# A change to a kernel

A Trainium2 kernel in raw Bass. Each change is traced through the code before it is run; then its result is given, and at the end why.

## The inputs

From the reference program:

~~~python
kernel_name = 'mk_xattn_ffn_d1_seqx_r4_a8d2b6'
~~~

The reference program's inputs, by name, type and shape:

~~~text
x: float32 [16, 256, 256]
ctx_1024: float32 [16, 77, 256]
L0_xattn_w_q: float32 [256, 256]
L0_xattn_b_q: float32 [256]
L0_xattn_w_k: float32 [256, 256]
L0_xattn_b_k: float32 [256]
L0_xattn_w_v: float32 [256, 256]
L0_xattn_b_v: float32 [256]
L0_xattn_w_o: float32 [256, 256]
L0_xattn_b_o: float32 [256]
L0_ffn_router_w: float32 [256, 8]
L0_ffn_gate_w: float32 [8, 256, 1024]
L0_ffn_up_w: float32 [8, 256, 1024]
L0_ffn_down_w: float32 [8, 1024, 256]
~~~

## The kernel

This version passes the check below. Parts that the changes do not touch are left out, as marked.

~~~python
from contextlib import ExitStack
import numpy as np
import concourse.bass as bass
from concourse import mybir
from concourse.alu_op_type import AluOpType as ALU
F32 = mybir.dt.float32
F16 = mybir.dt.float16
I32 = mybir.dt.int32
U32 = mybir.dt.uint32
ACT = mybir.ActivationFunctionType
AX = mybir.AxisListType
P = 128
B, S, D = 16, 256, 256
KS = 77
H, DK = 16, 16
E, F = 8, 1024
T = B * S
KC = D // P
NT = S // P
FC = F // P
HG = 4
UNITS = NT * H // HG
VW = DK + 1
EPS = 1e-5
WS = 32.0
S_SCALE = 1.0 / (WS * WS * 4.0)
H_DOWN = 1.0 / 256.0
TS = 256
TILE = P
LEAST = 4
PAD = LEAST * TILE
TILES = 2 * T // TILE + LEAST * E
REGION = T + PAD
RW = D + E + 1
WCOLS = 3 * KC * F
PIECE = 512
PIECES = WCOLS // PIECE
EARLY_AT = (2, 5)
FIRST_WEIGHTS = (1, 2, 0)
PIECES_AT = (0, 2, 4, 6, 8, 10, 12)
FIRST_AT = (0, 3, 6, 9, 12)
PREPARING = 3
AHEAD = 3
HELD_FROM = 11
STEPS = 2
FS = FC // STEPS
RSQRT_SEED = 0x5F3759DF
LN_STEPS = 1 + 3 + 9 + 1
SHORT = 2
LOW_ON_ACT = (0, 1, 2, 3, 4, 5, 6)
ROUTE = 3
STAGES = 6
SCATTER = NT * 16
HEADS = P // DK
SPREAD = HEADS * 16
BY_SP = 4
class At:
    def __init__(self, plus, reg=None, times=0):
        self.plus, self.reg, self.times = plus, reg, times
    def __add__(self, n):
        return At(self.plus + n, self.reg, self.times)
    def __sub__(self, n):
        return self + (-n)
    def value(self, per, k=0):
        n = per * self.plus + k
        return n if self.reg is None else self.reg * (per * self.times) + n
def after(eng, sem, value):
    if not isinstance(value, int) or value > 0:
        eng.wait_ge(sem, value)
def apart(eng, passed):
    eng.sem_inc(passed, 1)
def build(nc, x, ctx_t, w_q, b_q, w_k, b_k, w_v, b_v, w_o, b_o, router_w, gate_w, up_w, down_w, out):
    rows_dram = nc.dram_tensor("expert_rows", (E * REGION, RW), F32, kind="Internal").ap()
    x_tiles = x.rearrange("(b t p) d -> b p t d", t=NT, p=P)
    out_tiles = out[0:T, :].rearrange("(b t p) d -> b p t d", t=NT, p=P)
    with ExitStack() as stack:
        def sb(name, shape, dt=F32):
            return stack.enter_context(nc.sbuf_tensor(name, shape, dt))
        def bank(name):
            return stack.enter_context(nc.psum_tensor(name, [P, 512], F32))
        def sem(name):
            return stack.enter_context(nc.semaphore(name))
        ident = sb("ident", [P, P])
        ident16 = sb("ident16", [P, P], F16)
        before = sb("before", [P, P], F16)
# ... lines 86 to 101 left out
        bk32 = sb("bk32", [P, KC])
# ... lines 103 to 108 left out
        xin = sb("xin", [P, NT, D])
        xn = sb("xn", [P, NT, D])
        ln_stats = sb("ln_stats", [P, 2 * NT, 6])
        ln_mv = sb("ln_mv", [P, 2 * NT, 2])
# ... lines 113 to 119 left out
        q_lo = sb("q_lo", [P, 2, KC, S], F16)
        cx = sb("cx", [P, KC, KS])
        cx_hi = sb("cx_hi", [P, KC, KS], F16)
        cx_lo = sb("cx_lo", [P, KC, KS], F16)
        k_full = sb("k_full", [P, KC, KS])
        v_full = sb("v_full", [KS, D])
        k_parts = sb("k_parts", [P, 2, KC, KS], F16)
        k_diag = sb("k_diag", [P, 2, 2, KC, P // DK, KS], F16)
        v_parts = sb("v_parts", [KS, 2, 2, H, VW], F16)
        row_max = sb("row_max", [P, 2, HG])
        probs = sb("probs", [P, 2, HG, KS])
        pt_hi = sb("pt_hi", [KS, 2, HG * P], F16)
        pt_lo = sb("pt_lo", [KS, 2, HG * P], F16)
        inv_sum = sb("inv_sum", [P, H])
        att = sb("att", [P, NT, D])
# ... lines 135 to 180 left out
        ps_probs = [banks[2], banks[3]]
        ps_att, ps_a, ps_r, ps_c = banks[4:8]
        ps_logits = ps_r[:, 0:NT * E].rearrange("p (t e) -> p t e", t=NT)
        ps_ranks = [ps_r[:, (NT + n) * E:(NT + n + 1) * E] for n in range(NT + 1)]
# ... lines 185 to 203 left out
        cx_in = sem("cx_in")
        xn_ready = sem("xn_ready")
        xt_turned = sem("xt_turned")
        xt_hi_ready = sem("xt_hi_ready")
        xt_lo_ready = sem("xt_lo_ready")
# ... lines 209 to 212 left out
        cx_lo_ready = sem("cx_lo_ready")
        kv_made = sem("kv_made")
        kv_full = sem("kv_full")
        k_part = sem("k_part")
        v_part = sem("v_part")
        kd_ready = sem("kd_ready")
        kd_clear = sem("kd_clear")
        zero_set = sem("zero_set")
        k_first = sem("k_first")
        s_made = sem("s_made")
        max_ready = sem("max_ready")
# ... lines 224 to 285 left out
        def load_expert(eng, e):
            for m, w in enumerate((gate_w, up_w)):
                eng.dma_start(e_stage[:, m * KC * F:(m + 1) * KC * F].rearrange("p (c f) -> p c f", c=KC),
                              w[bass.ds(e, 1), :, :].rearrange("a (c p) f -> p (a c) f", p=P)).then_inc(e_in, 16)
            eng.dma_start(e_stage[:, 2 * KC * F:].rearrange("p (c d) -> p c d", c=FC),
                          down_w[bass.ds(e, 1), :, :].rearrange("a (c p) d -> p (a c) d", p=P)).then_inc(e_in, 16)
        def load_piece(eng, e, n, ready):
            m, k = divmod(n, PIECES // 3)
            cols = slice(n * PIECE, (n + 1) * PIECE)
            if m < 2:
                c, half = divmod(k, F // PIECE)
                eng.dma_start(e_stage[:, cols], (gate_w, up_w)[m][e, c * P:(c + 1) * P, half * PIECE:(half + 1) * PIECE]).then_inc(ready, 16)
            else:
                down_rows = PIECE // D * P
                eng.dma_start(e_stage[:, cols].rearrange("p (c d) -> p c d", d=D),
                              down_w[e, k * down_rows:(k + 1) * down_rows, :].rearrange("(c p) d -> p c d", p=P)).then_inc(ready, 16)
        def load_tile(eng, at):
            rows16 = rows_dram.bitcast(F16)
            eng.dma_start_transpose(raw[:], rows16[at, 0:2 * D]).then_inc(raw_in, 16)
            eng.dma_start(raw_tail[:], rows_dram[at, D:RW]).then_inc(tail_landed, 16)
        def landed(eng, j, plus=0):
            for half in scattered:
                after(eng, half, j.value(SCATTER, plus))
        def rows_at(j):
            return j.plus % 2 + (2 if j.reg is None and j.plus >= B - 2 else 0)
        def spread_key(eng, par, h):
            own = slice(h * DK, (h + 1) * DK)
            eng.dma_start(k_diag[own, par, :, :, h, :], k_parts[own]).then_inc(kd_ready, 16)
        def batches(eng, body, last_rounds):
            for first in range(STAGES):
                body(*[At(first - stage) if first >= stage else None for stage in range(STAGES)])
            with eng.Fori(0, (B - STAGES) // 2) as k:
                for odd in range(2):
                    body(*[At(STAGES + odd - stage, k, 2) for stage in range(STAGES)])
            for first in range(B, B + 2):
                body(*[At(first - stage) if first - stage < B else None for stage in range(STAGES)])
            last_rounds(At(B - 1), At(B - 2), At(B - 3))
        def early_pieces(n):
            first, end = EARLY_AT
            per = PIECES // (end - first)
            if n and n.reg is None and first <= n.plus < end:
                return range((n.plus - first) * per, (n.plus - first + 1) * per)
            return ()
        def is_first(j):
            return bool(j) and j.reg is None and j.plus == 0
        def ps_v(j):
            return ps_r[0:KS, 0:D] if is_first(j) else ps_a[0:KS, KC * KS:KC * KS + D]
        def ps_x(j):
            return ps_c if is_first(j) else ps_a
        def unit(c, b, a, u):
            at, v = (c, u + UNITS) if u < 0 else (b, u) if u < UNITS else (a, u - UNITS)
            return (at, v) if at else None
        def low_done(eng, i, u):
            back, v = divmod(u, UNITS)
            on_act = v in LOW_ON_ACT
            done = [w for w in range(v + 1) if (w in LOW_ON_ACT) == on_act]
            per = len(LOW_ON_ACT) if on_act else UNITS - len(LOW_ON_ACT)
            after(eng, lo_by_act if on_act else lo_by_dve, i.value(per, per * back + len(done)))
        def of_act(u):
            return len([w for w in LOW_ON_ACT if w <= u])
        def pieces_at(e, j, s):
            at, n = (PIECES_AT, j * STEPS + s) if e else (FIRST_AT, (j - AHEAD + 1) * STEPS + s)
            return range(at[n], at[n + 1])
        def tile_count(eng, e):
            least = LEAST if e else AHEAD + 2
            return eng.value_load(tiles_i[0:1, e:e + 1], min_val=least, max_val=T // TILE)
        @block.sync
        def _(sp):
            weights = (w_q, w_k, w_v, w_o)
            def load_weight(n):
                sp.dma_start(w_stage[:, n, :, :], weights[n].rearrange("(c p) e -> p c e", p=P)).then_inc(w_in[n], 16)
            sp.dma_start(xin[:], x_tiles[0]).then_inc(x_in, 16)
            sp.dma_start(cx[:], ctx_t[0].rearrange("(c p) k -> p c k", p=P)).then_inc(cx_in, 16)
            for n in FIRST_WEIGHTS:
                load_weight(n)
            sp.dma_start(bq[:], b_q).then_inc(r_in, 16)
            sp.dma_start(bk[:], b_k).then_inc(r_in, 16)
            sp.dma_start(bv[:], b_v.partition_broadcast(KS)).then_inc(r_in, 16)
            sp.dma_start(bo[:], b_o.partition_broadcast(1)).then_inc(r_in, 16)
            sp.dma_start(r_stage[:], router_w.rearrange("(c p) e -> p c e", p=P)).then_inc(r_in, 16)
            load_weight(3)
            sp.dma_start(xres[:], x_tiles[0]).then_inc(xres_in, 16)
            def load_a(j):
                after(sp, xn_ready, j.value(NT))
                sp.dma_start(xin[:], x_tiles[bass.ds(j.value(1), 1)].rearrange("a p t d -> p (a t) d")).then_inc(x_in, 16)
                after(sp, cx_lo_ready, j.value(1))
                sp.dma_start(cx[:], ctx_t[bass.ds(j.value(1), 1)].rearrange("a (c p) k -> p (a c) k", p=P)).then_inc(cx_in, 16)
            def store_c(j):
                after(sp, x2_ready, j.value(1, 1))
                sp.dma_start(out_tiles[bass.ds(j.value(1), 1)].rearrange("a p t d -> p (a t) d"), x2[:]).then_inc(x2_out, 16)
            def load_c(j):
                after(sp, x2_ready, j.value(1))
                sp.dma_start(xres[:], x_tiles[bass.ds(j.value(1), 1)].rearrange("a p t d -> p (a t) d")).then_inc(xres_in, 16)
            def spread_keys(j, heads=range(HEADS)):
                after(sp, k_part, j.value(2, 2))
                apart(sp, passed)
                after(sp, s_made, j.value(UNITS, -UNITS))
                apart(sp, passed)
                for h in heads:
                    spread_key(sp, j.plus % 2, h)
            def round_of(j):
                load_a(j)
                spread_keys(j - 1)
                store_c(j - 3)
                load_c(j - 2)
# ... lines 391 to 402 left out
            def load_second(chunks):
                for n in chunks:
                    after(sp, e1_in, 16 * n)
                    load_piece(sp, 1, n, e1_in)
            def load_rows(g):
                after(sp, raw_free, g)
                load_tile(sp, slice(g * TILE, (g + 1) * TILE))
# ... lines 410 to 424 left out
            def pad_expert(e):
                at = sp.value_load(pad_i[0:1, e:e + 1], min_val=0, max_val=E * REGION - PAD)
                sp.dma_start(rows_dram[bass.ds(at, PAD), :].rearrange("(s p) w -> p s w", p=P),
                             pads[:]).then_inc(pad_out, 16)
# ... lines 429 to 458 left out
        def _(pe):
            def three(dst, a_hi, a_lo, b_hi, b_lo, chunks, ends=True):
                for c in range(chunks):
                    pe.matmul(dst, a_hi(c), b_hi(c), start=c == 0, stop=False)
                    pe.matmul(dst, a_hi(c), b_lo(c), start=False, stop=False)
                    mm = pe.matmul(dst, a_lo(c), b_hi(c), start=False, stop=ends and c == chunks - 1)
                return mm
            def first_use(j, sem, value):
                if j.reg is None and j.plus == 0:
                    pe.wait_ge(sem, value)
            def turn_x(j):
                after(pe, xn_ready, j.value(NT, NT))
                if not is_first(j):
                    after(pe, kv_full, j.value(KC + 1, KC + 1))
                for t in range(NT):
                    for c in range(KC):
                        mm = pe.transpose(ps_x(j)[:, c * S + t * P:c * S + (t + 1) * P], xn[:, t, c * P:(c + 1) * P], ident[:])
                mm.then_inc(xt_turned, 1)
            def project_k(j):
                after(pe, cx_lo_ready, j.value(1, 1))
                after(pe, q_lo_ready, j.value(KC))
                after(pe, kv_full, j.value(KC + 1))
                first_use(j, w_lo_ready, 1)
                for m in range(KC):
                    mm = three(ps_a[:, m * KS:(m + 1) * KS],
                          lambda c: w_hi[:, 1, c, m * P:(m + 1) * P], lambda c: w_lo[:, 1, c, m * P:(m + 1) * P],
                          lambda c: cx_hi[:, c, :], lambda c: cx_lo[:, c, :], KC)
                if is_first(j):
                    mm.then_inc(k_first, 1)
            def project_v(j):
                first_use(j, w_lo_ready, 2)
                three(ps_v(j), lambda c: cx_hi[:, c, :], lambda c: cx_lo[:, c, :],
                      lambda c: w_hi[:, 2, c, :], lambda c: w_lo[:, 2, c, :], KC).then_inc(kv_made, 1)
            def project_q(j):
                after(pe, xt_lo_ready, j.value(1, 1))
                first_use(j, w_lo_ready, 3)
                for m in range(KC):
                    mm = three(ps_x(j)[:, m * S:(m + 1) * S],
                               lambda c: w_hi[:, 0, c, m * P:(m + 1) * P], lambda c: w_lo[:, 0, c, m * P:(m + 1) * P],
                               lambda c: xt_hi[:, c, :], lambda c: xt_lo[:, c, :], KC)
                mm.then_inc(q_made, 1)
            def score(i, par, u):
                t, v = divmod(u, UNITS // NT)
                m, half = divmod(v, 2)
                if u == 0:
                    after(pe, q_lo_ready, i.value(KC, KC))
                    after(pe, kd_ready, i.value(SPREAD, SPREAD))
                after(pe, shifted, i.value(UNITS, u - 1))
                keys = [k_diag[:, par, l, m, half * HG:(half + 1) * HG, :].rearrange("p h k -> p (h k)") for l in range(2)]
                three(ps_score[u % 2][:, 0:HG * KS],
                      lambda c: q_hi[:, par, m, t * P:(t + 1) * P], lambda c: q_lo[:, par, m, t * P:(t + 1) * P],
                      lambda c: keys[0], lambda c: keys[1], 1).then_inc(s_made, 1)
            def turn_probs(i, u):
                after(pe, exp_ready, i.value(UNITS, u + 1))
                low_done(pe, i, u - 2)
                for h in range(HG):
                    mm = pe.matmul(ps_probs[u % 2][0:KS, h * P:(h + 1) * P], probs[:, u % 2, h, :], ident[:], is_transpose=True,
                                   start=h == 0, stop=h == HG - 1)
                mm.then_inc(p_turned, 1)
            def take_high(i, u):
                after(pe, pt_hi_ready, i.value(UNITS, u + 1))
                pe.matmul(ps_probs[u % 2][0:KS, :], minus16[0:KS, 0:KS], pt_hi[:, u % 2, :],
                          start=False, stop=True, skip_group_check=True).then_inc(p_rest, 1)
            def weigh_values(i, par, u):
# ... lines 523 to 534 left out
            def turn_att(j):
                after(pe, att_ready, j.value(NT, NT))
                after(pe, x2_ready, j.value(1))
                for t in range(NT):
                    for c in range(KC):
                        mm = pe.transpose(ps_c[:, c * S + t * P:c * S + (t + 1) * P], att[:, t, c * P:(c + 1) * P], ident[:])
                mm.then_inc(at_turned, 1)
            def project_o(j):
                after(pe, at_lo_ready, j.value(1, 1))
                first_use(j, w_lo_ready, 4)
                first_use(j, bo_ready, 5)
                for t in range(NT):
                    mm = three(ps_c[:, t * D:(t + 1) * D],
                               lambda c: at_hi[:, c, t * P:(t + 1) * P], lambda c: at_lo[:, c, t * P:(t + 1) * P],
                               lambda c: w_hi[:, 3, c, :], lambda c: w_lo[:, 3, c, :], KC, False)
                    mm = pe.matmul(ps_c[:, t * D:(t + 1) * D], row_ones[:], bo_parts[:], start=False, stop=True)
                mm.then_inc(o_made, 1)
            def turn_x2(r, par):
                after(pe, row_ready, r.value(2, 2))
                after(pe, slots_ready, r.value(1))
                parts = rows[:, par, :, 0:D].bitcast(F16)
                for c in range(KC):
                    for l in range(2):
                        for t in range(NT):
                            mm = pe.transpose(ps_x2t[:, c, l, t * P:(t + 1) * P],
                                              parts[:, t, l * D + c * P:l * D + (c + 1) * P], ident16[:])
                mm.then_inc(x2_turned, 1)
            def router(r):
                after(pe, x2t_ready, r.value(1, 1))
                first_use(r, w_lo_ready, 5)
                for t in range(NT):
                    mm = three(ps_logits[:, t, :],
                               lambda c: x2t[:, c, 0, t * P:(t + 1) * P], lambda c: x2t[:, c, 1, t * P:(t + 1) * P],
                               lambda c: r_hi[:, c, :], lambda c: r_lo[:, c, :], KC)
                mm.then_inc(logits_made, 1)
            def ranks(r):
                after(pe, both_ready, r.value(1, 1))
                pe.matmul(ps_ranks[0], before[:], both16[:, 0, :], start=True, stop=True)
                pe.matmul(ps_ranks[1], before[:], both16[:, 1, :], start=True, stop=False)
                pe.matmul(ps_ranks[1], ones16[:], both16[:, 0, :], start=False, stop=True)
                pe.matmul(ps_ranks[2], ones16[:], both16[:, 0, :], start=True, stop=False)
                pe.matmul(ps_ranks[2], ones16[:], both16[:, 1, :], start=False, stop=True).then_inc(ranks_made, 1)
            pe.wait_ge(const_ready, 9)
            def body(n, a, b, c, r, z):
                extra = {0: [(z, ranks)],
                         1: [(not is_first(a) and a, turn_x), (c, turn_att)],
                         2: [(a, project_q)],
                         3: [(c, project_o)],
                         4: [(r, lambda r: turn_x2(r, rows_at(r)))],
                         5: [(r, router)],
                         7: [(n, project_k), (is_first(n) and n, turn_x), (n, project_v)]}
                for u in range(UNITS):
                    if at := unit(c, b, a, u + 2):
                        score(at[0], at[0].plus % 2, at[1])
                    if at := unit(c, b, a, u - 2):
                        weigh_values(at[0], at[0].plus % 2, at[1])
                    if (at := unit(c, b, a, u - 1)) and at[1] in LOW_ON_ACT:
                        take_high(*at)
                    if b:
                        turn_probs(b, u)
                    for at, stage in extra.get(u, []):
                        if at:
                            stage(at)
            def gate_up(g, parity, s, part=range(FS)):
                if s == 0 and part[0] == 0:
                    pe.wait_ge(xg_ready, g + 1)
                for k in part:
                    f = s * FS + k
                    for m, dst in ((0, ps_gate[s]), (1, ps_up[s])):
                        at = lambda c: m * KC * F + c * F + f * P
                        mm = three(dst[:, k * TILE:(k + 1) * TILE],
                                   lambda c: e_hi[:, parity, at(c):at(c) + P], lambda c: e_lo[:, parity, at(c):at(c) + P],
                                   lambda c: xg[:, c, :], lambda c: xg[:, KC + c, :], KC)
                if part[-1] == FS - 1:
                    mm.then_inc(gu_made, 1)
            def down(g, parity, s, back=0, part=range(FS)):
                pe.wait_ge(h_lo_ready, g * STEPS + (s + 1 - back * STEPS))
                if s == 0 and part[0] == 0:
                    after(pe, y_ready, g)
                for k in part:
                    f = s * FS + k
                    at = 2 * KC * F + f * D
                    pe.matmul(ps_y[:, 0:D], h_hi[:, f, :], e_hi[:, parity, at:at + D], start=f == 0, stop=False)
                    pe.matmul(ps_y[:, 0:D], h_hi[:, f, :], e_lo[:, parity, at:at + D], start=False, stop=False)
                    mm = pe.matmul(ps_y[:, 0:D], h_lo[:, f, :], e_hi[:, parity, at:at + D], start=False, stop=f == FC - 1)
                if s == STEPS - 1 and part[-1] == FS - 1:
                    mm.then_inc(y_made, 1)
            def tile(g, parity, parity_before, follows):
                gate_up(g, parity, 0)
                if follows:
                    down(g, parity_before, 1, 1)
                gate_up(g, parity, 1)
                down(g, parity, 0)
# ... lines 628 to 663 left out
            counts += [tile_count(pe, e) for e in range(E // 2, E)]
            rest = pe.value_load(rest_i[:], min_val=LEAST - 1, max_val=T // TILE - 1)
            first = 0
            for e in range(E):
                parity, last = e % 2, e == E - 1
                pe.wait_ge(e_lo_ready, (e + 1) * PIECES)
                tile(first if e else AHEAD, parity, 1 - parity, e > 0)
                with pe.Fori(1 if e else AHEAD + 1, rest if last else counts[e]) as j:
                    tile(pe.snap(first + j), parity, parity, True)
                if last:
                    tile(pe.snap(first + rest), parity, parity, True)
                first = pe.snap(first + counts[e])
            down(first, parity, 1, 1)
        @block.scalar
        def _(act):
            def split_weight(n):
                act.wait_ge(w_in[n], 16)
                act.activation(w_hi[:, n, :, :], w_stage[:, n, :, :], ACT.Copy, scale=WS).then_inc(w_hi_ready, 1)
            def split_later():
                split_weight(3)
                act.wait_ge(r_in, 80)
                act.activation(r_hi[:], r_stage[:], ACT.Copy, scale=WS).then_inc(w_hi_ready, 1)
                act.wait_ge(bias_ready, 6)
            def clear_keys(par):
                act.wait_ge(zero_set, 1)
                act.activation(k_diag[:, par].rearrange("p l c h k -> p (l c h k)"),
                               zero[:].broadcast_to([P, 2 * KC * HEADS * KS]), ACT.Copy).then_inc(kd_clear, 1)
            def spread_half():
                act.wait_ge(kd_clear, 1)
                act.wait_ge(k_part, 2)
                for h in range(BY_SP, HEADS):
                    spread_key(act, 0, h)
            clear_keys(0)
            for n in FIRST_WEIGHTS:
                split_weight(n)
            def split_x(j):
                after(act, xt_turned, j.value(1, 1))
                after(act, q_made, j.value(1))
                act.activation(xt_hi[:].rearrange("p c s -> p (c s)"), ps_x(j)[:], ACT.Copy).then_inc(xt_hi_ready, 1)
            def split_q(j, par):
                after(act, q_made, j.value(1, 1))
                after(act, s_made, j.value(UNITS, -UNITS))
                for m in range(KC):
                    act.activation(q_hi[:, par, m, :], ps_x(j)[:, m * S:(m + 1) * S], ACT.Identity,
                                   bias=bq32[:, m:m + 1]).then_inc(q_hi_ready, 1)
            def exponentials(i, u):
                after(act, shifted, i.value(UNITS, u + 1))
                act.activation(probs[:, u % 2, :, :], probs[:, u % 2, :, :], ACT.Exp, scale=S_SCALE).then_inc(exp_ready, 1)
            def split_probs(i, u):
                after(act, p_turned, i.value(UNITS, u + 1))
                after(act, pv_made, i.value(UNITS, u - 1))
                act.activation(pt_hi[:, u % 2, :], ps_probs[u % 2][0:KS, :], ACT.Copy).then_inc(pt_hi_ready, 1)
            def split_att(j):
                after(act, at_turned, j.value(1, 1))
                after(act, o_made, j.value(1))
                act.activation(at_hi[:].rearrange("p c s -> p (c s)"), ps_c[:], ACT.Copy).then_inc(at_hi_ready, 1)
            def copy_x2(r):
                after(act, x2_turned, r.value(1, 1))
                act.activation(x2t[:].rearrange("p c l s -> p (c l s)"), ps_x2t[:].rearrange("p c l s -> p (c l s)"),
                               ACT.Copy).then_inc(x2t_ready, 1)
            def split_weights(e, parity, n):
                cols = slice(n * PIECE, (n + 1) * PIECE)
                act.activation(e_hi[:, parity, cols], e_stage[:, cols], ACT.Copy, scale=WS).then_inc(e_hi_ready, 1)
            def router_exp(r):
                after(act, shift_ready, r.value(1, 1))
                act.activation(expl[:], expl[:], ACT.Exp, scale=1.0 / WS).then_inc(expl_ready, 1)
            def low_probs(i, u):
                after(act, p_rest, i.value(len(LOW_ON_ACT), of_act(u)))
                act.activation(pt_lo[:, u % 2, :], ps_probs[u % 2][0:KS, :], ACT.Copy).then_inc(lo_by_act, 1)
            def norm(j, which, src, dst, used, per, ready, m):
                after(act, ln, m.value(LN_STEPS, LN_STEPS))
                after(act, used, j.value(per))
                for t in range(NT):
                    at = which * NT + t
                    act.activation(dst[:, t, :], src[:, t, :], ACT.Identity, bias=ln_bias[:, at:at + 1],
                                   scale=ln_rstd[:, at:at + 1]).then_inc(ready, 1)
            def body(n, a, b, c, r, z):
                m = a or (r and r + 3)
                first = is_first(a)
                second = a and a.reg is None and a.plus == 1
                extra = {0: [(a and not second, lambda _: norm(a, 0, xin, xn, xt_turned, 1, xn_ready, m)),
                             (first, lambda _: split_x(a)), (first, lambda _: spread_half())],
                         1: [(not first and a, split_x), (c, split_att)],
                         2: [(r, lambda j: norm(j, 1, x2, x2n, row_ready, 2, x2n_ready, m))],
                         3: [(a, lambda j: split_q(j, j.plus % 2)), (first, lambda _: split_later()), (first, lambda _: clear_keys(1)),
                             (first, lambda _: norm(n, 0, xin, xn, xt_turned, 1, xn_ready, n))],
                         4: [(r, copy_x2)],
                         7: [(r, router_exp)]}
                for u in range(UNITS):
                    if (at := unit(c, b, a, u - 1)) and at[1] in LOW_ON_ACT:
                        low_probs(*at)
                    if at := unit(c, b, a, u + 1):
                        exponentials(*at)
                    if b:
                        split_probs(b, u)
                    for at, stage in extra.get(u, []):
                        if at:
                            stage(at)
            def silu(g, s):
                act.wait_ge(gu_made, g * STEPS + (s + 1))
                act.activation(g_act[:, s, :], ps_gate[s][:], ACT.Silu, scale=1.0 / WS).then_inc(silu_ready, 1)
            def high_h(g, s):
                act.wait_ge(h_ready, g * STEPS + (s + 1))
                act.activation(h_hi[:, s * FS:(s + 1) * FS, :].rearrange("p f t -> p (f t)"), h_full[:, s, :],
                               ACT.Copy).then_inc(h_hi_ready, 1)
            def silu_step(g, s):
                silu(g, s)
                high_h(g, s)
            def fetch(k, function):
                after(act, seeded, k)
                act.activation(seed[:], ident[0:1, 0:1], function).then_inc(seeded, 1)
            def last_rounds(c, r, z):
                norm(r, 1, x2, x2n, row_ready, 2, x2n_ready, c + 2)
                fetch(0, ACT.Silu)
                silu(0, 0)
                split_att(c)
                high_h(0, 0)
                copy_x2(r)
                fetch(1, ACT.Exp)
                router_exp(r)
                silu(0, 1)
                norm(c, 1, x2, x2n, row_ready, 2, x2n_ready, c + 3)
                high_h(0, 1)
                silu_step(1, 0)
                copy_x2(c)
                fetch(2, ACT.Exp)
# ... lines 790 to 799 left out
            for e in range(E):
                n = tile_count(act, e)
                prepare = (PREPARING if e else AHEAD + 1) if e + 1 < E else 0
                def follow(pieces):
                    for piece in pieces if e + 2 < E else ():
                        act.wait_ge(e_lo_ready, (e + 1) * PIECES + piece + 1)
                        load_piece(act, e + 2, piece, piece_in)
                split = ()
                for j in range(0 if e else AHEAD, prepare):
                    for s in range(STEPS):
# ... lines 810 to 813 left out
                        for piece in split:
                            if e and piece == 0:
                                act.wait_ge(piece_in, 16 * (PIECES * (e - 1) + FIRST_AT[2]))
                            if e == 1 and piece == FIRST_AT[2]:
                                act.wait_ge(late_in, 16 * (PIECES - FIRST_AT[2]))
                            split_weights(e + 1, 1 - e % 2, piece)
                        if not e:
                            follow(pieces_at(e, j - 1, s))
                if e:
# ... lines 823 to 829 left out
        def _(dve):
            def twos(ap):
                return ap.unsqueeze(2)
            def low_weight(k, n):
                dve.wait_ge(w_hi_ready, k)
                dve.scalar_tensor_tensor(w_lo[:, n, :, :].rearrange("p c e -> p (c e)"),
                                         w_stage[:, n, :, :].rearrange("p c e -> p (c e)"), WS,
                                         w_hi[:, n, :, :].rearrange("p c e -> p (c e)"), ALU.mult, ALU.subtract).then_inc(w_lo_ready, 1)
            def prepare():
                dve.memset(ln_mv[:], 0.0).then_inc(bias_ready, 1)
                dve.memset(bo_parts[:], 0.0).then_inc(bo_ready, 1)
                dve.memset(row_ones[:], WS).then_inc(bo_ready, 1)
                dve.wait_ge(bias_ready, 1)
            def prepare_first(n0):
# ... lines 844 to 848 left out
                dve.wait_ge(r_in, 80)
                for full, scaled in ((bq, bq32), (bk, bk32), (bv, bv32)):
                    dve.tensor_scalar(scaled[:], full[:], WS, None, ALU.mult).then_inc(bias_ready, 1)
                dve.tensor_scalar(bo_wide[:], bo[:], WS, None, ALU.mult).then_inc(bo_ready, 1)
                dve.wait_ge(bias_ready, 6)
                full_k(n0)
                low_x(n0)
            def prepare_later():
                dve.wait_ge(bo_ready, 3)
                dve.tensor_copy(bo_parts[0:1, :], bo_wide[:]).then_inc(bo_ready, 1)
                dve.wait_ge(bo_ready, 4)
                dve.tensor_tensor(bo_parts[2 * DK:2 * DK + 1, :], bo_wide[:], bo_parts[0:1, :], ALU.subtract).then_inc(bo_ready, 1)
                low_weight(4, 3)
                dve.wait_ge(w_hi_ready, 5)
                dve.scalar_tensor_tensor(r_lo[:], r_stage[:], WS, r_hi[:], ALU.mult, ALU.subtract).then_inc(w_lo_ready, 1)
            def sum_x(j, which, src, come, per, ready):
                after(dve, come, j.value(per, per))
                for t in range(NT):
                    ins = dve.bn_stats(ln_stats[:, which * NT + t, :], src[:, t, :])
                ins.then_inc(ready, 1)
            def statistics(m, n, c):
                cols = slice(0 if n else NT, 2 * NT if c else NT)
                var, tmp, rstd, bias, mv = ln_var[:, cols], ln_tmp[:, cols], ln_rstd[:, cols], ln_bias[:, cols], ln_mv[:, cols, :]
                done = 0
                def step(ins):
                    nonlocal done
                    ins.then_inc(ln, 1)
                    done += 1
                def settle():
                    after(dve, ln, m.value(LN_STEPS, done))
                if n:
                    after(dve, x_summed, n.value(1, 1))
                if c:
                    after(dve, x2_summed, c.value(1, 1))
                apart(dve, passed)
                for at in range(2 * NT)[cols]:
                    ins = dve.bn_aggr(ln_mv[:, at, :], ln_stats[:, at, :])
                step(ins)
                yield
                settle()
                step(dve.tensor_scalar(var, mv[:, :, 1], EPS, None, ALU.add))
                yield
                settle()
                step(dve.tensor_scalar(tmp.bitcast(I32), var.bitcast(I32), 1, None, ALU.logical_shift_right))
                yield
                settle()
                if n:
                    after(dve, xn_ready, n.value(NT))
                if c:
                    after(dve, x2n_ready, c.value(NT))
                step(dve.tensor_scalar(rstd.bitcast(I32), tmp.bitcast(I32), -1.0, float(RSQRT_SEED), ALU.mult, ALU.add))
                for _ in range(3):
                    yield
                    settle()
                    step(dve.tensor_tensor(tmp, rstd, rstd, ALU.mult))
                    yield
                    settle()
                    step(dve.scalar_tensor_tensor(tmp, tmp, -0.5, var, ALU.mult, ALU.mult))
                    yield
                    settle()
                    step(dve.scalar_tensor_tensor(rstd, tmp, 1.5, rstd, ALU.add, ALU.mult))
                yield
                settle()
                step(dve.scalar_tensor_tensor(bias, mv[:, :, 0], -1.0, rstd, ALU.mult, ALU.mult))
                assert done == LN_STEPS
            def low_x(j):
                after(dve, xt_hi_ready, j.value(1, 1))
                dve.tensor_tensor(xt_lo[:].rearrange("p c s -> p (c s)"), ps_x(j)[:], xt_hi[:].rearrange("p c s -> p (c s)"),
                                  ALU.subtract).then_inc(xt_lo_ready, 1)
            def full_k(j):
                if is_first(j):
                    dve.wait_ge(k_first, 1)
                after(dve, k_part, j.value(2))
                for m in range(KC):
                    dve.tensor_scalar(k_full[:, m, :], ps_a[:, m * KS:(m + 1) * KS], bk32[:, m:m + 1], None,
                                      ALU.add).then_inc(kv_full, 1)
            def full_kv(j):
                after(dve, kv_made, j.value(1, 1))
                if not is_first(j):
                    full_k(j)
                after(dve, v_part, j.value(2))
                dve.tensor_tensor(v_full[:], ps_v(j), bv32[:], ALU.add).then_inc(kv_full, 1)
            def high_rows(r, par):
                after(dve, x2n_ready, r.value(NT, NT))
                if par < 2:
                    landed(dve, r, -SCATTER)
                dve.tensor_copy(rows[:, par, :, 0:D].bitcast(F16)[:, :, 0:D], x2n[:]).then_inc(row_hi_ready, 1)
            def low_q(j, par):
                after(dve, q_hi_ready, j.value(KC, KC))
                for m in range(KC):
                    dve.scalar_tensor_tensor(q_lo[:, par, m, :], ps_x(j)[:, m * S:(m + 1) * S], bq32[:, m:m + 1],
                                             q_hi[:, par, m, :], ALU.add, ALU.subtract).then_inc(q_lo_ready, 1)
            def scores(u):
                return ps_score[u % 2][:, 0:HG * KS].rearrange("p (h k) -> p h k", h=HG)
            def maximum(i, u):
                after(dve, s_made, i.value(UNITS, u + 1))
                dve.tensor_reduce(row_max[:, u % 2, :], scores(u), AX.X, ALU.max).then_inc(max_ready, 1)
            def shift(i, u):
                after(dve, max_ready, i.value(UNITS, u + 1))
                after(dve, p_turned, i.value(UNITS, u - 1))
                dve.tensor_tensor(probs[:, u % 2, :, :], scores(u), twos(row_max[:, u % 2, :]).broadcast_to([P, HG, KS]),
                                  ALU.subtract).then_inc(shifted, 1)
            def low_probs(i, u):
                after(dve, pt_hi_ready, i.value(UNITS, u + 1))
                dve.tensor_tensor(pt_lo[:, u % 2, :], ps_probs[u % 2][0:KS, :], pt_hi[:, u % 2, :],
                                  ALU.subtract).then_inc(lo_by_dve, 1)
            def normalize(i, t):
                heads = ps_att[:, 0:H * VW].rearrange("p (h w) -> p h w", h=H)
                after(dve, pv_made, i.value(UNITS, (t + 1) * UNITS // NT))
                dve.reciprocal(inv_sum[:], heads[:, :, DK]).then_inc(inv_ready, 1)
                after(dve, inv_ready, i.value(NT, t + 1))
                after(dve, at_turned, i.value(1))
                dve.tensor_tensor(att[:, t, :].rearrange("p (h w) -> p h w", h=H), heads[:, :, 0:DK],
                                  twos(inv_sum[:]).broadcast_to([P, H, DK]), ALU.mult).then_inc(att_ready, 1)
            def low_att(j):
                after(dve, at_hi_ready, j.value(1, 1))
                dve.tensor_tensor(at_lo[:].rearrange("p c s -> p (c s)"), ps_c[:], at_hi[:].rearrange("p c s -> p (c s)"),
                                  ALU.subtract).then_inc(at_lo_ready, 1)
            def residual(j):
                after(dve, o_made, j.value(1, 1))
                after(dve, xres_in, j.value(16, 16))
                after(dve, x2_out, j.value(16))
                after(dve, x2n_ready, j.value(NT))
                dve.scalar_tensor_tensor(x2[:].rearrange("p t d -> p (t d)"), ps_c[:], 1.0 / (WS * WS),
                                         xres[:].rearrange("p t d -> p (t d)"), ALU.mult, ALU.add).then_inc(x2_ready, 1)
            def wide(ap):
                return ap.unsqueeze(2).broadcast_to([P, NT, E])
            def route_top(r):
                done = 0
                def step(ins):
                    nonlocal done
                    ins.then_inc(route, 1)
                    done += 1
                def settle():
                    after(dve, route, r.value(ROUTE, done))
# ... lines 984 to 1005 left out
                def step(ins):
                    nonlocal done
                    ins.then_inc(route_w, 1)
                    done += 1
# ... lines 1010 to 1021 left out
            def take_slots(r, par):
                after(dve, ranks_made, r.value(1, 1))
                done = 0
                if r.reg is None and r.plus == HELD_FROM:
                    dve.tensor_scalar(next_row[:, 0:1], next_row[:, 0:1], float(AHEAD * TILE), None, ALU.max).then_inc(first_held, 1)
                    dve.wait_ge(first_held, 1)
                def step(ins):
                    nonlocal done
                    ins.then_inc(route_s, 1)
                    done += 1
                def settle():
                    after(dve, route_s, r.value(4, done))
# ... lines 1034 to 1046 left out
            def low_weights(e, parity, n):
                cols = slice(n * PIECE, (n + 1) * PIECE)
                dve.wait_ge(e_hi_ready, e * PIECES + (n + 1))
                dve.scalar_tensor_tensor(e_lo[:, parity, cols], e_stage[:, cols], WS, e_hi[:, parity, cols],
                                         ALU.mult, ALU.subtract).then_inc(e_lo_ready, 1)
            def body(n, a, b, c, r, z):
                m = n or (c and c + 3)
                under_way = []
                def between():
                    for chain in under_way:
                        next(chain, None)
                def finish(chain):
                    for _ in chain:
                        pass
                def start(chain):
                    under_way.append(chain)
                if n and not b:
                    filling(n, a)
                    return
                weights_chain = combine_weights(z, z.plus % 2) if z else None
                slots_chain = take_slots(z, z.plus % 2) if z else None
                inner = {2: [(a, low_x)],
                         3: [(n, lambda j: sum_x(j, 0, xin, x_in, 16, x_summed)),
                             (r, lambda j: high_rows(j, rows_at(j)))],
                         4: [(c, residual)]}
# ... lines 1072 to 1081 left out
                for u in range(UNITS):
# ... lines 1083 to 1086 left out
                    if following:
                        maximum(*following)
                        between()
                    if (at := unit(c, b, a, u - 1)) and at[1] not in LOW_ON_ACT:
                        low_probs(*at)
                        between()
# ... lines 1093 to 1105 left out
            def filling(n, a):
                if not a:
                    prepare()
                    sum_x(n, 0, xin, x_in, 16, x_summed)
                    for _ in statistics(n, n, None):
                        pass
                    prepare_first(n)
                    return
                full_kv(a)
                sum_x(n, 0, xin, x_in, 16, x_summed)
                for k, _ in enumerate(statistics(n, n, None)):
                    if k == LN_STEPS // 2:
# ... lines 1118 to 1124 left out
                def step(ins):
                    nonlocal done
                    ins.then_inc(counted, 1)
                    done += 1
                    dve.wait_ge(counted, done)
# ... lines 1130 to 1137 left out
            def take_rows(g):
                dve.wait_ge(raw_in, g * 16 + 16)
                after(dve, gu_made, g * STEPS)
                dve.tensor_copy(xg[:], raw[:]).then_inc(xg_ready, 1)
                dve.wait_ge(tail_landed, g * 16 + 16)
                after(dve, tail_kept, g)
                dve.tensor_copy(tail_in[:], raw_tail[:]).then_inc(raw_free, 1)
            def keep_tail(g):
                dve.wait_ge(raw_free, g + 1)
                after(dve, meta_ready, g * 2)
                dve.tensor_copy(tail[:], tail_in[:]).then_inc(tail_kept, 1)
            def finish(g, e, y_to=y_sb, tok_to=tok_row, used=None):
                if used is None:
                    dve.wait_ge(added, g * 16)
                dve.wait_ge(tail_kept, g)
                dve.tensor_copy(tok_to[:], tail[:, E:E + 1].bitcast(U32)).then_inc(meta_ready, 1)
                dve.tensor_copy(w_row[:], tail[:, e:e + 1]).then_inc(meta_ready, 1)
                dve.wait_ge(meta_ready, g * 2)
                dve.wait_ge(y_made, g)
                dve.tensor_scalar(y_to[:], ps_y[:, 0:D], w_row[:], 8.0 / WS, ALU.mult, ALU.mult).then_inc(y_ready, 1)
            def combine(g, s):
                dve.wait_ge(silu_ready, g * STEPS + (s + 1))
                dve.scalar_tensor_tensor(h_full[:, s, :], ps_up[s][:], H_DOWN, g_act[:, s, :],
                                         ALU.mult, ALU.mult).then_inc(h_ready, 1)
            def low_h(g, s):
                dve.wait_ge(h_hi_ready, g * STEPS + (s + 1))
                dve.tensor_tensor(h_lo[:, s * FS:(s + 1) * FS, :].rearrange("p f t -> p (f t)"), h_full[:, s, :],
                                  h_hi[:, s * FS:(s + 1) * FS, :].rearrange("p f t -> p (f t)"), ALU.subtract).then_inc(h_lo_ready, 1)
            def tile(g, e, e_before, goes_on, pieces=((), ())):
                combine(g, 0)
                if e_before is not None:
                    finish(g, e_before)
                low_h(g, 0)
# ... lines 1171 to 1180 left out
                def run(*chains):
                    left = list(chains)
                    while left:
                        left = [chain for chain in left if next(chain, False) is None]
# ... lines 1185 to 1251 left out
        def _(pool):
# ... lines 1253 to 1275 left out
            def write_pads():
                pool.wait_ge(const_ready, 9)
                pool.wait_ge(ones_set, 4)
                pool.dma_start(rows_dram[0:AHEAD * TILE, :].rearrange("(s p) w -> p s w", p=P), pads[:, 0:AHEAD, :]).then_inc(pad_ahead, 16)
                pool.dma_start(out[T:T + TS, :].rearrange("(s p) d -> p s d", p=P), pads[:, 0:TS // P, 0:D]).then_inc(added, 16)
# ... lines 1281 to 1295 left out
            def split_cx(j):
                after(pool, cx_in, j.value(16, 16))
                after(pool, kv_made, j.value(1))
                apart(pool, passed)
                pool.tensor_copy(cx_hi[:], cx[:]).then_inc(cx_hi_ready, 1)
                after(pool, cx_hi_ready, j.value(1, 1))
                pool.tensor_tensor(cx_lo[:], cx[:], cx_hi[:], ALU.subtract).then_inc(cx_lo_ready, 1)
            def split_kv(j, par):
                after(pool, kv_full, j.value(KC + 1, KC if is_first(j) else KC + 1))
                after(pool, kd_ready, j.value(SPREAD))
                apart(pool, passed)
                pool.tensor_copy(k_parts[:, 0, :, :], k_full[:]).then_inc(k_part, 1)
                after(pool, k_part, j.value(2, 1))
                pool.tensor_tensor(k_parts[:, 1, :, :], k_full[:], k_parts[:, 0, :, :], ALU.subtract).then_inc(k_part, 1)
                if is_first(j):
                    pool.wait_ge(kv_full, KC + 1)
                after(pool, pv_made, j.value(UNITS, -UNITS))
                v_heads = v_full[:].rearrange("k (h w) -> k h w", h=H)
# ... lines 1314 to 1332 left out
            def scatter(r, par, apart_by, part=range(2 * NT)):
                if r.reg is None and r.plus == 0:
                    pool.wait_ge(pad_ahead, 16)
                after(pool, row_ready, r.value(2, 2))
# ... lines 1337 to 1347 left out
            def body(n, a, b, c, r, z):
# ... lines 1349 to 1352 left out
                if n:
                    split_cx(n)
                if not a:
                    if n:
                        write_pads()
# ... lines 1358 to 1361 left out
            def add(g, y_from=y_sb, tok_from=tok_row):
                pool.wait_ge(added, g * 16 + 16)
                pool.wait_ge(y_ready, g + 1)
                apart(pool, passed)
                pool.indirect_dma_start(out, bass.IndirectOffsetOnAxis(tok_from[:], 0),
                                        y_from[:], None, compute_op=ALU.add).then_inc(added, 16)
            def last_rounds(c, r, z):
                make_rows(r, rows_at(r))
                scatter(z, rows_at(z), 2)
                make_rows(c, rows_at(c))
                scatter(r, rows_at(r), 2)
                scatter(c, rows_at(c), 0)
                pool.wait_ge(x2_out, 16 * B)
                add(0, y_first, tok_first)
# ... lines 1376 to 1387 left out
def kernel(**inputs):
# ... lines 1389 to 1405 left out
    args = [nc.dram_tensor(n, a.shape, mybir.dt.from_np(a.dtype), kind="ExternalInput").ap() for n, a in arrays.items()]
    args.append(nc.dram_tensor("out_0", (T + TS, D), F32, kind="ExternalOutput").ap())
# ... lines 1408 to 1411 left out
~~~

## The check

Each version is built for the chip and then run in the instruction-level simulator with its race detector on. The run must end, and the outputs must be finite and agree with the reference within bounds. A version can fail by a data race, a semaphore race, a deadlock, NaN or inf, wrong values, a read of memory that it has not written, or a refusal by the build. The simulator fills memory that was never written with NaN and refuses most reads of bytes that still belong to an earlier tile.

## Change 1, to the kernel above

~~~diff
--- before.py
+++ after.py
@@ -706,6 +706,12 @@
                 for m in range(KC):
                     act.activation(q_hi[:, par, m, :], ps_x(j)[:, m * S:(m + 1) * S], ACT.Identity,
                                    bias=bq32[:, m:m + 1]).then_inc(q_hi_ready, 1)
+            def full_k(j):
+                after(act, kv_made, j.value(1, 1))
+                after(act, k_part, j.value(2))
+                for m in range(KC):
+                    act.activation(k_full[:, m, :], ps_a[:, m * KS:(m + 1) * KS], ACT.Identity,
+                                   bias=bk32[:, m:m + 1]).then_inc(kv_full, 1)
             def exponentials(i, u):
                 after(act, shifted, i.value(UNITS, u + 1))
                 act.activation(probs[:, u % 2, :, :], probs[:, u % 2, :, :], ACT.Exp, scale=S_SCALE).then_inc(exp_ready, 1)
@@ -741,7 +747,8 @@
                 m = a or (r and r + 3)
                 first = is_first(a)
                 second = a and a.reg is None and a.plus == 1
-                extra = {0: [(a and not second, lambda _: norm(a, 0, xin, xn, xt_turned, 1, xn_ready, m)),
+                extra = {0: [(a and not first, lambda _: full_k(a)),
+                             (a and not second, lambda _: norm(a, 0, xin, xn, xt_turned, 1, xn_ready, m)),
                              (first, lambda _: split_x(a)), (first, lambda _: spread_half())],
                          1: [(not first and a, split_x), (c, split_att)],
                          2: [(r, lambda j: norm(j, 1, x2, x2n, row_ready, 2, x2n_ready, m))],
@@ -916,16 +923,12 @@
                 dve.tensor_tensor(xt_lo[:].rearrange("p c s -> p (c s)"), ps_x(j)[:], xt_hi[:].rearrange("p c s -> p (c s)"),
                                   ALU.subtract).then_inc(xt_lo_ready, 1)
             def full_k(j):
-                if is_first(j):
-                    dve.wait_ge(k_first, 1)
-                after(dve, k_part, j.value(2))
+                dve.wait_ge(k_first, 1)
                 for m in range(KC):
                     dve.tensor_scalar(k_full[:, m, :], ps_a[:, m * KS:(m + 1) * KS], bk32[:, m:m + 1], None,
                                       ALU.add).then_inc(kv_full, 1)
             def full_kv(j):
                 after(dve, kv_made, j.value(1, 1))
-                if not is_first(j):
-                    full_k(j)
                 after(dve, v_part, j.value(2))
                 dve.tensor_tensor(v_full[:], ps_v(j), bv32[:], ALU.add).then_inc(kv_full, 1)
             def high_rows(r, par):
~~~

### Trace

1. The hunks in order.
 - Scalar, new `full_k(j)`: waits on `kv_made` and `k_part`, reads `ps_a[:, 0:KC*KS]` (PSUM) and `bk32`, writes `k_full` (SBUF), and adds KC = 2 to `kv_full`.
 - Scalar `body`, `extra[0]`: `full_k(a)` for every `a` but the first, ahead of `norm`.
 - Vector `full_k`: now waits on `k_first` without a condition, and the `k_part` wait goes.
 - Vector `full_kv`: the call to `full_k(j)` for later rounds goes. The waits on `kv_made` and `v_part` and the write of `v_full` stay.

2. Operands of the new instruction. `k_full` is `[P, KC, KS]` F32 in SBUF. The source slices are `ps_a[:, 0:77]` and `ps_a[:, 77:154]`, F32 in PSUM, which ScalarE may read. The bias `bk32[:, m:m+1]` is a `[P, 1]` F32 operand. ACTIVATE gives `func(scale * in + bias)`, so Identity yields `in + bk32`, the sum that `ALU.add` gave. `split_q` already uses the same form with `bq32`. Operands and arithmetic hold.

3. Who writes `bk32` before ScalarE reads it? `prepare_first` writes it with `then_inc(bias_ready, 1)`. Part of `prepare_first` is left out, but the printed wait after those writes is `dve.wait_ge(bias_ready, 6)`. ScalarE runs `split_later`, ending in `act.wait_ge(bias_ready, 6)`, in the body where `a` is round 0. The first new `full_k` comes in the body where `a` is round 1, later on the same queue. The read is ordered.

4. Round 0 on VectorE. `prepare_first(n0)` calls `full_k(n0)`. Before, `is_first` held and `k_part` was compared with 0, which `after` skips. Now only `k_first >= 1` is waited for, as before in effect. `kv_full` goes to 2; `full_kv` for round 0 then makes it 3. The dropped wait was empty there.

5. Counts of `kv_full` for later rounds. Round 1: ScalarE adds 2, VectorE adds 1, total 6. Round 7: 24. Round 15: 48. Waits: `turn_x` wants `j.value(3, 3)`, so 6, 24, 48; `project_k` wants 3j, so 3, 21, 45; `split_kv` wants 3j + 3 for j > 0.
 Could some round's target be met by a mixture including the following round? Round j+1 increments need `kv_made >= j+2`, from `project_v(j+1)`, behind `project_k(j+1)` on TensorE, which waits for `kv_full >= 3(j+1)`. So no increment of round j+1 lands before round j is whole. Each target needs all three increments, whichever engine comes last. The semaphore is sound.

6. `k_full` overwritten too early? The Pool reads `k_full` twice in `split_kv(j-1)`, the second read ending with `k_part` at 2j. The new function waits `after(act, k_part, j.value(2))`, that is 2 for round 1 and 30 for round 15. That also orders round 1 behind VectorE's write of round 0, since the Pool waited for it. The Pool's read of round j waits for 3j + 3, hence for both ScalarE writes. This is covered.

7. Deadlock? ScalarE at u = 0 runs `exponentials`, then `split_probs(b, 0)`, then `full_k(a)`. Take a = 1, b = 0. `split_probs(b, 0)` waits for `p_turned >= 1`, from `turn_probs(b, 0)` in TensorE's body for this round. That stands behind `project_v(1)`, the last item at u = 7 of the preceding body. So `kv_made >= 2` asks for nothing beyond what ScalarE already waited for. `k_part >= 2` is likewise behind: `score` of round 0 needed `kd_ready >= 128`, and the spreads wait for `k_part` 2. `turn_x(1)` at u = 1 then needs `kv_full >= 6`, and ScalarE reaches its share at u = 0 ahead of `split_x` at u = 1. In the middle trip k = 2, odd = 0, a is round 9 and b round 8, with the same order; in the first body after the loop, a is 15 and b is 14. No cycle shows.

8. Bank `ps_a` against TensorE. `kv_made` is attached to the last matmul of `project_v`, and matmuls complete in program order, so `project_k` is done when ScalarE reads. The next write into the bank is `turn_x(j)`, behind `kv_full >= 3j + 3`, thus behind both ScalarE reads and VectorE's read. TensorE is kept apart.

9. Bank `ps_a` between ScalarE and VectorE. For j > 0, `ps_v(j)` returns `ps_a[0:KS, KC * KS:KC * KS + D]`, columns 154 to 409 of partitions 0 to 76. `ps_a` is one `[P, 512]` F32 tensor, 2 KiB per partition, so one bank. ScalarE reads columns 0 to 153 of all 128 partitions: quadrants 0, 1 and 2 are shared.
 Does anything order the two? ScalarE waits `kv_made >= j+1` and `k_part >= 2j`. VectorE waits the same `kv_made >= j+1` and `v_part >= 2j`. None is signalled by the other engine's read: `kv_full` is waited for by neither side here, and `k_part` and `v_part` concern round j-1. Before the change both reads stood on VectorE's one queue.

10. Could an indirect chain order them? ScalarE's earlier waits at u = 0 are `shifted` for unit 1 of b and `p_turned` for unit 0; they would order VectorE's read first only if `full_kv(a)` stood ahead of that shift on VectorE's queue. Even then, issue before the shift would have to mean completion. The place of `full_kv` in VectorE's `body` is left out for a > 0. In the other direction, ScalarE's `kv_full` increments reach VectorE only by way of `turn_x` or the Pool, after `kv_full` is complete, which already includes VectorE's own read. So ScalarE-first is not enforced by `kv_full` here, and VectorE-first has no printed line.

11. Is reading on both sides harmless? The Trainium skill's PSUM page says that two engines on one bank and quadrant at once raise a collision, ScalarE read with VectorE read included and disjoint columns too, and that colliding reads mostly return wrong data. The printed kernel keeps these engines apart elsewhere: `low_x` waits `xt_hi_ready`, `low_q` waits `q_hi_ready` for both halves, `low_att` waits `at_hi_ready`. The first exposed round is a = 1.

12. Weighing. Counts, the `k_full` handover, the bias and progress all close. What remains is the unordered pair on bank `ps_a`: ScalarE's `full_k` and VectorE's add into `v_full`, both released by one `kv_made`. The forecast is a PSUM bank conflict in round 1. Doubt remains over the hidden place of `full_kv` and over whether a pair of reads is reported.

Verdict before the run: it fails with a data race (chance of passing: 34 in 100).

### Result

The version failed with a data race.

~~~text
PsumBankConflict: PSUM bank conflict (core 0): Activation READ(bank5) and the earlier DVE READ(bank5) both use PSUM bank 5, partitions 0-31, and nothing orders them: the earlier instruction is DVE instruction #61 and engine Activation is only synchronized with DVE instructions through #60.
Prior Instruction I-7627 : DVE TensorTensor wait:S[v_part]>=2 out=[dt.float32@v_full_set:[[256, 77], [1, 256]]] in=[dt.float32@bank5_set+154:[[512, 77], [1, 256]], dt.float32@bv32_set:[[256, 77], [1, 256]]] op=AluOpType.add  update:S[kv_full]++1
Current Instruction I-5994 : ACT Activation wait:S[k_part]>=2 out=[dt.float32@k_full_set:[[154, 128], [1, 77]]] in=[dt.float32@bank5_set:[[512, 128], [1, 77]], dt.float32@bk32_set:[[2, 128], [1, 1]], 1, 0] func=ActivationFunctionType.Identity  update:S[kv_full]++1
~~~

## Trying a fix

Step 9 found this fault: Activation's `full_k` reads `bank5` (`ps_a`) while DVE instruction #61, the `v_full` add behind `v_part`>=2, may still read it. ACT is synchronized only through #60, so it must additionally wait for that add's own `kv_full` increment.

~~~diff
--- before.py
+++ after.py
@@ -709,4 +709,5 @@
             def full_k(j):
                 after(act, kv_made, j.value(1, 1))
+                after(act, kv_full, j.value(KC + 1, 1))
                 after(act, k_part, j.value(2))
                 for m in range(KC):
~~~

Before ScalarE adds for round j, `kv_full` stands at 3j, so 3j + 1 can come only from VectorE's add; in round 1 that is 4. Later increments follow this wait. `turn_x` still sees 3j + 3. The main risk is a cycle if the left-out place of `full_kv` needs ScalarE's later work, but #61 was reached before ScalarE's read, which makes that unlikely. A hidden second fault is the smaller risk. Chance of passing: 88 in 100.

The patched version passed the check.

The pass confirms that waiting for VectorE's `kv_full` increment orders the two reads and leaves no deadlock in the simulator; the patched version was not run on a chip. It cures the fault and keeps the change. What it gives up is the overlap of ScalarE's K reads with VectorE's V read in one bank; ScalarE now also waits for whatever VectorE's add waits for, `v_part` included. The kept `kv_made` wait is now implied. The forecast's deadlock risk rested on left-out lines.

## Why change 1 failed

The deciding rule is the message's, and the Trainium skill's PSUM page agrees: two engines in one bank and quadrant can collide when nothing orders them, read against read and disjoint columns included. Before the change both reads stood on VectorE's one queue. On a chip an overlap would raise the error and mostly corrupt the reads; whether these two overlap in time is not run.

The trace in hindsight. The forecast was right. Step 9 decided it, with step 11 supplying the read-against-read rule.

Step 10 is false in "reach VectorE only by way of `turn_x` or the Pool": `project_k` of the next round also waits for `kv_full` at 3j + 3. It needs all three increments too, so `kv_full` still does not enforce ScalarE-first. Its list of ScalarE's earlier waits at u = 0 also leaves out the `pv_made` wait in `split_probs`, which is skipped in round 1, where b is round 0, but not in later rounds.

Step 10 also rested on the unprinted place of `full_kv` in VectorE's `body`. The result settles that, as placed, no earlier wait of ScalarE's covers the read, and that the checker reports a pair of reads. The pass of the patched version shows that the added wait closes no cycle, and no second fault appeared behind the first.

To carry over. When one of two reads of a PSUM bank moves to another engine, check that some wait orders the two reads in every shared quadrant, even over disjoint columns; a common producer semaphore releases both at once.
